# A change to a kernel

A Trainium2 kernel in Tile. Each change is traced through the code before it is run; then its result is given, and at the end why.

## The kernel

This version passes the check below.

~~~python
from contextlib import ExitStack
import concourse.bass as bass
import concourse.tile as tile
from concourse import mybir
from concourse.bass import ts
from concourse.masks import make_identity
from concourse._compat import with_exitstack
F32 = mybir.dt.float32
BF16 = mybir.dt.bfloat16
I32 = mybir.dt.int32
U32 = mybir.dt.uint32
AF = mybir.ActivationFunctionType
ALU = mybir.AluOpType
AX = mybir.AxisListType
PSUM = bass.MemoryType.PSUM
P = 128
L = 256
TB = 512
NSEQ = TB // L
NTT = TB // P
NGR = 2
SL = 256
BIG = 3.0e38
RSQRT = float(0x5F3759DF)
@with_exitstack
def tile_layers(
    ctx: ExitStack,
    tc: tile.TileContext,
    xT: bass.AP,
    wvT: bass.AP,
    bv: bass.AP,
    woT: bass.AP,
    bo: bass.AP,
    w_x: bass.AP,
    w_dt: bass.AP,
    b_dt: bass.AP,
    a_log: bass.AP,
    d_skip: bass.AP,
    w_so: bass.AP,
    b_so: bass.AP,
    gate_w: bass.AP,
    w1: bass.AP,
    w2: bass.AP,
    outT: bass.AP,
):
    nc = tc.nc
    NTOK = xT.shape[1]
    NE, _, FF = w1.shape
    NFC = FF // P
    R = w_dt.shape[0]
    NS = a_log.shape[1]
    GT = NTOK // NGR
    GB = GT // TB
    GN = GT // P
    NJ = (2 * GT + NE * (SL - 1)) // SL
    SC = SL // P
    W = P + 1
    NSL = NJ * SL
    const = ctx.enter_context(tc.tile_pool(name="const", bufs=1))
    res = ctx.enter_context(tc.tile_pool(name="res", bufs=2))
    wk = ctx.enter_context(tc.tile_pool(name="wk", bufs=2))
    sm = ctx.enter_context(tc.tile_pool(name="sm", bufs=2))
    fp = ctx.enter_context(tc.tile_pool(name="fp", bufs=3))
    sp = ctx.enter_context(tc.tile_pool(name="sp", bufs=2))
    ps = ctx.enter_context(tc.tile_pool(name="ps", bufs=1, space=PSUM))
    def matmul(out, lhsT, rhs, start=True, stop=True):
        nc.tensor.matmul(out=out, lhsT=lhsT, rhs=rhs, start=start, stop=stop)
    def bank(tag, name, shape=(P, TB)):
        return ps.tile(list(shape), F32, tag=tag, name=name)
    def load(name, shape, src, engine):
        t = const.tile(shape, F32, tag=name, name=name)
        engine.dma_start(out=t, in_=src)
        return t
    def load_x(b):
        t = wk.tile([P, TB], F32, tag="xT", name=f"xT_{b}", bufs=4)
        nc.sync.dma_start(out=t, in_=xT[:, ts(b, TB)])
        return t
    wv_s = load("wv_s", [P, P], wvT, nc.scalar)
    wo_s = load("wo_s", [P, P], woT, nc.scalar)
    xT_s = {b: load_x(b) for b in range(4)}
    bv_s = load("bv_s", [P, 1], bv, nc.scalar)
    bo_s = load("bo_s", [P, 1], bo, nc.scalar)
    gw_s = load("gw_s", [P, NE], gate_w, nc.scalar)
    wx_s = load("wx_s", [P, R + 2 * NS], w_x, nc.scalar)
    wdt_s = load("wdt_s", [R, P], w_dt, nc.scalar)
    bdt_s = load("bdt_s", [P, 1], b_dt, nc.scalar)
    na_s = load("na_s", [P, NS], a_log, nc.scalar)
    dsk_s = load("dsk_s", [P, 1], d_skip, nc.scalar)
    wso_s = load("wso_s", [P, P], w_so, nc.scalar)
    bso_s = load("bso_s", [P, 1], b_so, nc.scalar)
    ident = const.tile([P, P], F32, tag="ident", name="ident")
    make_identity(nc, ident)
    def filled(name, shape, value, dtype=F32):
        t = const.tile(shape, dtype, tag=name, name=name)
        nc.gpsimd.memset(t, value)
        return t
    ones_d = filled("ones_d", [P, P], 1.0 / P)
    blank = filled("blank", [P, SC, W], 0.0)
    nc.gpsimd.iota(
        blank[:, :, P : P + 1].bitcast(U32), pattern=[[0, SC], [0, 1]], base=2 * GT,
        channel_multiplier=0,
    )
    onesb = filled("onesb", [P, P], 1.0, BF16)
    before = const.tile([P, P], BF16, tag="before", name="before")
    nc.gpsimd.affine_select(
        out=before, in_=onesb, pattern=[[1, P]], compare_op=ALU.is_gt, fill=0.0, base=0,
        channel_multiplier=-1,
    )
    rank = const.tile([P, GN, NE], F32, tag="rank", name="rank")
    for e in range(NE):
        nc.gpsimd.memset(rank[:, :, e : e + 1], float(NE - e))
    tcarry = filled("tcarry", [P, NE, GN], 1.0)
    nc.gpsimd.memset(tcarry[:, :, 0:1], 0.0)
    tileno = const.tile([1, NJ, NE], F32, tag="tileno", name="tileno")
    nc.gpsimd.iota(
        tileno, pattern=[[1, NJ], [0, NE]], base=0, channel_multiplier=0,
        allow_small_or_imprecise_dtypes=True,
    )
    goal = const.tile([P, 2, GN], U32, tag="goal", name="goal")
    nc.gpsimd.iota(goal, pattern=[[1, 2], [2 * P, GN]], base=0, channel_multiplier=2)
    one_c = filled("one_c", [P, 1], 1.0)
    lneps = filled("lneps", [P, 1], 13.815510557964274)
    ones_l = filled("ones_l", [P, L], 1.0)
    decay = []
    for i in range(2):
        t = const.tile([P, 2, NSEQ, L], F32, tag=f"decay{i}", name=f"decay{i}")
        nc.gpsimd.memset(t[:, :, :, 0:1], 0.0)
        decay.append(t)
    slots = [
        [tc.dram_tile([NSL, W], F32, name=f"slots{k}_{g}") for k in range(2)] for g in range(NGR)
    ]
    ys = [tc.dram_tile([2 * GT, P], F32, name=f"ys_{g}") for g in range(NGR)]
    def clear(g, k):
        nc.sync.dma_start(
            out=slots[g][k - 1].rearrange("(j p c) w -> p j (c w)", p=P, c=SC),
            in_=blank.rearrange("p c w -> p (c w)").unsqueeze(1).to_broadcast([P, NJ, SC * W]),
        )
    clear(0, 1)
    pt = bank("t", "wvt_p")
    nc.tensor.transpose(pt[:, 0:P], wv_s, ident)
    wv_t = wk.tile([P, P], F32, tag="wtmp", name="wv_t")
    nc.vector.tensor_copy(wv_t, pt[:, 0:P])
    pw = bank("h", "watt_p")
    matmul(pw[:, 0:P], wv_t, wo_s)
    wvo = wk.tile([P, P], F32, tag="wtmp", name="wvo")
    nc.vector.tensor_copy(wvo, pw[:, 0:P])
    centre = wk.tile([P, P], F32, tag="wtmp", name="centre")
    nc.gpsimd.tensor_tensor(centre, ident, ones_d, ALU.subtract)
    pw = bank("t", "wcen_p")
    matmul(pw[:, 0:P], centre, wvo)
    iw = const.tile([P, 2, P], F32, tag="iw", name="iw")
    nc.gpsimd.tensor_copy(iw[:, 0, :], ident)
    nc.vector.tensor_copy(iw[:, 1, :], pw[:, 0:P])
    pb = bank("h", "batt_p")
    bvw = wk.tile([P, P], F32, tag="wtmp", name="bvw")
    nc.vector.tensor_copy(bvw, bv_s.to_broadcast([P, P]))
    bow = wk.tile([P, P], F32, tag="wtmp", name="bow")
    nc.vector.tensor_copy(bow, bo_s.to_broadcast([P, P]))
    matmul(pb[:, 0:P], bvw, wo_s, True, False)
    matmul(pb[:, 0:P], bow, ident, False, True)
    batt = const.tile([P, P], F32, tag="batt", name="batt")
    nc.vector.tensor_copy(batt, pb[:, 0:P])
    st = [dict() for _ in range(NGR)]
    for g in range(NGR):
        st[g]["x"] = res.tile([P, GN, P], F32, tag="x", name=f"x_{g}")
        st[g]["stats"] = res.tile([P, GN, 6], F32, tag="stats", name=f"stats_{g}")
    def rows(tag, name):
        return res.tile([P, GN, P], F32, tag=tag, name=name, bufs=3)
    def rstd_of(stats, n, name):
        def small(tag):
            return sm.tile([P, n], F32, tag=f"{tag}{n}", name=f"{tag}_{name}")
        mean, d, v = small("mean"), small("dif"), small("var")
        nc.vector.tensor_tensor(d, stats[:, :, 1], stats[:, :, 4], ALU.subtract)
        nc.vector.tensor_tensor(v, stats[:, :, 2], stats[:, :, 5], ALU.add)
        nc.vector.scalar_tensor_tensor(d, d, 0.25, d, ALU.mult, ALU.mult)
        nc.vector.tensor_scalar(v, v, 1.0 / P, 1e-5, ALU.mult, ALU.add)
        nc.vector.tensor_tensor(v, v, d, ALU.add)
        r, t = small("rstd"), small("rt")
        nc.vector.tensor_scalar(
            r.bitcast(I32), v.bitcast(I32), -0.5, RSQRT, ALU.mult, ALU.add
        )
        for _ in range(3):
            nc.vector.tensor_tensor(t, r, r, ALU.mult)
            nc.vector.scalar_tensor_tensor(t, t, -0.5, v, ALU.mult, ALU.mult)
            nc.vector.scalar_tensor_tensor(r, t, 1.5, r, ALU.add, ALU.mult)
        nc.vector.tensor_tensor(mean, stats[:, :, 1], stats[:, :, 4], ALU.add)
        nc.vector.scalar_tensor_tensor(mean, mean, -0.5, r, ALU.mult, ALU.mult)
        return r, mean
    def statistics(g, lo, n):
        for t in range(lo, lo + n):
            nc.vector.bn_stats(out=st[g]["stats"][:, t, :], in_=st[g]["x"][:, t, :])
    def normalize(out, g, lo, n, r, m):
        for t in range(n):
            nc.scalar.activation(
                out[:, t, :], st[g]["x"][:, lo + t, :], AF.Identity,
                bias=m[:, t : t + 1], scale=r[:, t : t + 1],
            )
    def transposed(x, lo, tag, name):
        pt = bank(tag, name)
        for t in range(NTT):
            nc.tensor.transpose(pt[:, ts(t, P)], x[:, lo + t, :], ident)
        return pt
    def attention(g, half):
        s = st[g]
        n = 2 * NTT
        lo = half * n
        pas = []
        for i in range(2):
            b = g * GB + 2 * half + i
            if b + 4 < NTOK // TB and b not in xT_s:
                xT_s[b] = load_x(b)
            xt = xT_s.pop(b)
            pa = bank("BC"[i], f"pa_{b}", [P, NTT, 2, P])
            for t in range(NTT):
                matmul(pa[:, t], xt[:, ts(t, P)], iw)
            pas.append(pa)
            if b + 4 < NTOK // TB:
                xT_s[b + 4] = load_x(b + 4)
        yield
        sts = sm.tile([P, n, 6], F32, tag="sts", name=f"sts_{g}_{half}")
        for t in range(n):
            nc.vector.bn_stats(out=sts[:, t, :], in_=pas[t // NTT][:, t % NTT, 0, :])
        r, _ = rstd_of(sts, n, f"a{g}_{half}")
        for t in range(n):
            nc.vector.scalar_tensor_tensor(
                s["x"][:, lo + t, :], pas[t // NTT][:, t % NTT, 1, :], r[:, t : t + 1], batt,
                ALU.mult, ALU.add,
            )
        for i in range(2):
            x = s["x"][:, lo + i * NTT : lo + (i + 1) * NTT, :]
            nc.vector.tensor_tensor(x, x, pas[i][:, :, 0, :], ALU.add)
        yield
        yield from gate(g, half, 1)
    def gate(g, half, k):
        s = st[g]
        n = 2 * NTT
        lo = half * n
        if half == 0:
            s["lg"] = res.tile([P, GN, NE], F32, tag="lg", name=f"lg{k}_{g}")
            s["xn"] = rows("u", f"xn{k}_{g}")
        statistics(g, lo, n)
        r, m = rstd_of(s["stats"][:, lo : lo + n, :], n, f"f{k}_{g}_{half}")
        for i in range(2):
            at = lo + i * NTT
            normalize(s["xn"][:, at : at + NTT, :], g, at, NTT, r[:, ts(i, NTT)], m[:, ts(i, NTT)])
            yield
            pt = transposed(s["xn"], at, "t", f"xnT{k}_{g}_{half}_{i}")
            xnT = wk.tile([P, TB], F32, tag="xnT", name=f"xnTs{k}_{g}_{half}_{i}")
            nc.scalar.copy(xnT, pt)
            yield
            lp = bank("t", f"lp{k}_{g}_{half}_{i}", [P, NTT, NE])
            for t in range(NTT):
                matmul(lp[:, t, :], xnT[:, ts(t, P)], gw_s)
            nc.vector.tensor_copy(s["lg"][:, at : at + NTT, :], lp)
            yield
    def route(g, k):
        s = st[g]
        def small(tag, width=NE, dtype=F32):
            return sm.tile([P, GN, width], dtype, tag=tag, name=f"{tag}{k}_{g}")
        def wide(t):
            return t.to_broadcast([P, GN, NE])
        lg = s["lg"]
        ohs, tops = [], []
        for i in range(2):
            top, at, oh = small(f"top{i}", 1), small(f"at{i}", 1), small(f"oh{i}")
            nc.vector.tensor_reduce(top, lg, AX.X, ALU.max)
            nc.vector.tensor_tensor(oh, lg, wide(top), ALU.is_equal)
            nc.vector.tensor_tensor(oh, oh, rank, ALU.mult)
            nc.vector.tensor_reduce(at, oh, AX.X, ALU.max)
            nc.vector.tensor_tensor(oh, rank, wide(at), ALU.is_equal)
            if i == 0:
                rest = small("rest")
                nc.vector.scalar_tensor_tensor(rest, oh, -BIG, lg, ALU.mult, ALU.add)
                lg = rest
            ohs.append(oh)
            tops.append(top)
        both = small("both", dtype=BF16)
        nc.vector.tensor_tensor(both, ohs[0], ohs[1], ALU.add)
        pc = bank("s", f"pc{k}_{g}", [P, 2, GN, NE])
        matmul(pc[:, 0], before, both)
        matmul(pc[:, 1], onesb, both)
        yield
        p1, p2 = small("p1", 1), small("p2", 1)
        nc.vector.tensor_tensor(p2, tops[1], tops[0], ALU.subtract)
        nc.scalar.activation(p2, p2, AF.Exp)
        def by_expert(tag, width=GN, dtype=F32):
            return sm.tile([P, NE, width], dtype, tag=tag, name=f"{tag}{k}_{g}")
        tot, cum = by_expert("tot"), by_expert("cum")
        nc.vector.tensor_copy(tot, pc[:, 1].rearrange("p t e -> p e t"))
        nc.vector.tensor_tensor_scan(
            cum.rearrange("p e t -> p (e t)"), tcarry.rearrange("p e t -> p (e t)"),
            tot.rearrange("p e t -> p (e t)"), 0.0, ALU.mult, ALU.add,
        )
        ni = by_expert("ni", 1, I32)
        nc.vector.tensor_scalar(ni, cum[:, :, GN - 1 : GN], float(SL - 1), None, ALU.add)
        nc.vector.tensor_scalar(ni, ni, 8, None, ALU.arith_shift_right)
        nt, ends = by_expert("nt", 1), by_expert("ends", 1)
        nc.vector.tensor_copy(nt, ni)
        nc.vector.tensor_tensor_scan(
            ends.rearrange("p e o -> p (e o)"), ones_l[:, :NE],
            nt.rearrange("p e o -> p (e o)"), 0.0, ALU.mult, ALU.add,
        )
        starts = by_expert("starts", 1)
        nc.vector.tensor_tensor(starts, ends, nt, ALU.subtract)
        nc.vector.tensor_tensor(cum, cum, tot, ALU.subtract)
        off = by_expert("off")
        nc.vector.scalar_tensor_tensor(
            off, starts.to_broadcast([P, NE, GN]), float(SL), cum, ALU.mult, ALU.add
        )
        slot = small("slot")
        nc.vector.tensor_tensor(slot, pc[:, 0], off.rearrange("p e t -> p t e"), ALU.add)
        s["idx"] = []
        for i in range(2):
            m, f, u = small("m"), small("sf", 1), small(f"idx{i}", 1, U32)
            nc.vector.tensor_tensor(m, ohs[i], slot, ALU.mult)
            nc.vector.tensor_reduce(f, m, AX.X, ALU.add)
            nc.vector.tensor_copy(u, f)
            s["idx"].append(u)
        nc.vector.tensor_scalar(p1, p2, 1.0, None, ALU.add)
        nc.vector.reciprocal(p1, p1)
        nc.vector.tensor_tensor(p2, p2, p1, ALU.mult)
        s["p"] = (p1, p2)
        yield
        over = sm.tile([1, NJ, NE], F32, tag="over", name=f"over{k}_{g}")
        ej = sm.tile([1, NJ], F32, tag="ej", name=f"ej{k}_{g}")
        s["eji"] = sm.tile([1, NJ], I32, tag="eji", name=f"eji{k}_{g}")
        def tile_experts():
            nc.vector.tensor_tensor(
                over, ends[0:1].rearrange("p e o -> p o e").to_broadcast([1, NJ, NE]), tileno,
                ALU.is_le,
            )
            nc.vector.tensor_reduce(ej, over, AX.X, ALU.add)
            nc.vector.tensor_scalar(s["eji"], ej, float(NE - 1), None, ALU.min)
        key = f"in{k}_{g}"
        for b in range(GB):
            lo = b * NTT
            for i in range(2):
                r = wk.tile([P, NTT, W], F32, tag="row", name=f"row{k}_{g}_{b}_{i}", bufs=4)
                nc.vector.tensor_tensor(
                    r[:, :, 0:P], s["xn"][:, lo : lo + NTT, :],
                    s["p"][i][:, lo : lo + NTT, :].to_broadcast([P, NTT, P]), ALU.mult,
                )
                nc.vector.tensor_copy(
                    r[:, :, P : P + 1].bitcast(U32), goal[:, i, lo : lo + NTT].unsqueeze(2)
                )
                for t in range(NTT):
                    inst = nc.gpsimd.indirect_dma_start(
                        out=slots[g][k - 1],
                        out_offset=bass.IndirectOffsetOnAxis(ap=s["idx"][i][:, lo + t, :], axis=0),
                        in_=r[:, t, :],
                        in_offset=None,
                    )
                    tc.declare_no_dep(inst.ins, group=key, reason="a slot has one token")
                    tc.add_to_no_dep_group(key, inst.ins)
                    if t % 2:
                        yield
            if b == 0:
                tile_experts()
    def experts(g, k, alone):
        s = st[g]
        xin = slots[g][k - 1].rearrange("(j p c) w -> j p c w", p=P, c=SC)
        key = f"out{k}_{g}"
        live = {}
        def fetch(j):
            n = f"{k}_{g}_{j}"
            e = nc.sync.value_load(s["eji"][0:1, j : j + 1], min_val=0, max_val=NE - 1)
            w1t = fp.tile([P, FF], F32, tag="w1t", name=f"w1t{n}")
            nc.sync.dma_start(out=w1t, in_=w1[bass.ds(e, 1)].rearrange("o d f -> d (o f)"))
            w2t = fp.tile([P, NFC, P], F32, tag="w2t", name=f"w2t{n}")
            nc.sync.dma_start(
                out=w2t, in_=w2[bass.ds(e, 1)].rearrange("o (c p) d -> p (o c) d", p=P)
            )
            xs = fp.tile([P, SC, W], F32, tag="xs", name=f"xs{n}", bufs=5)
            nc.sync.dma_start(out=xs, in_=xin[j])
            live[j] = dict(w1=w1t, w2=w2t, xs=xs)
        def enter(j):
            v, n = live[j], f"{k}_{g}_{j}"
            pt = bank("t", f"xsT{n}", [P, SL])
            for c in range(SC):
                nc.tensor.transpose(pt[:, ts(c, P)], v["xs"][:, c, 0:P], ident)
            v["xsT"] = fp.tile([P, SL], F32, tag="xsT", name=f"xsTs{n}", bufs=2)
            if alone:
                nc.vector.tensor_copy(v["xsT"], pt)
            else:
                nc.scalar.copy(v["xsT"], pt)
        def up(j, half):
            v, n = live[j], f"{k}_{g}_{j}"
            if half == 0:
                v["h"] = fp.tile([P, NFC, SL], F32, tag="h", name=f"h{n}", bufs=2)
            if not alone:
                ph = bank("h", f"ph{n}_{half}", [P, 2, SL])
            elif half == 0:
                v["ph"] = bank("BC"[j % 2], f"ph{n}", [P, NFC, SL])
                ph = v["ph"][:, 0:2]
            else:
                ph = v["ph"][:, 2:4]
            for i in range(2):
                matmul(ph[:, i], v["w1"][:, ts(2 * half + i, P)], v["xsT"])
            h = v["h"][:, 2 * half : 2 * half + 2]
            if alone and half:
                nc.vector.tensor_scalar(h, ph, 0.0, None, ALU.max)
            else:
                nc.scalar.activation(h, ph, AF.Relu)
        def down(j, half):
            v, n = live[j], f"{k}_{g}_{j}"
            if half == 0:
                v["py"] = bank("y", f"py{n}", [P, SL])
            for c in (2 * half, 2 * half + 1):
                matmul(v["py"], v["w2"][:, c, :], v["h"][:, c], c == 0, c == NFC - 1)
            if half:
                v["yT"] = fp.tile([P, SL], F32, tag="yT", name=f"yT{n}", bufs=2)
                nc.scalar.copy(v["yT"], v["py"])
        def leave(j):
            v, n = live.pop(j), f"{k}_{g}_{j}"
            pt = bank("t" if not alone else "h", f"yr{n}", [P, SC, P])
            for c in range(SC):
                nc.tensor.transpose(pt[:, c], v["yT"][:, ts(c, P)], ident)
            yr = fp.tile([P, SC, P], F32, tag="yr", name=f"yrs{n}")
            if alone:
                nc.vector.tensor_copy(yr, pt)
            else:
                nc.scalar.copy(yr, pt)
            for c in range(SC):
                inst = nc.gpsimd.indirect_dma_start(
                    out=ys[g],
                    out_offset=bass.IndirectOffsetOnAxis(
                        ap=v["xs"][:, c, P : P + 1].bitcast(U32), axis=0
                    ),
                    in_=yr[:, c, :],
                    in_offset=None,
                    bounds_check=2 * GT - 1,
                    oob_is_err=False,
                )
                tc.declare_no_dep(inst.ins, group=key, reason="a row has one slot")
                tc.add_to_no_dep_group(key, inst.ins)
        fetch(0)
        fetch(1)
        enter(0)
        up(0, 0)
        yield
        up(0, 1)
        yield
        for j in range(NJ):
            if j + 2 < NJ:
                fetch(j + 2)
            if j + 1 < NJ:
                enter(j + 1)
            yield
            if j >= 1:
                leave(j - 1)
            yield
            if j + 1 < NJ:
                up(j + 1, 0)
            yield
            down(j, 0)
            yield
            if j + 1 < NJ:
                up(j + 1, 1)
            yield
            down(j, 1)
            yield
        leave(NJ - 1)
        yield
    def collect(g, k, b):
        y = wk.tile([P, NTT, 2, P], F32, tag="yy", name=f"yy{k}_{g}_{b}")
        nc.sync.dma_start(
            out=y.rearrange("p t i d -> p t (i d)"),
            in_=ys[g].rearrange("(t p i) d -> p t (i d)", p=P, i=2)[
                :, b * NTT : (b + 1) * NTT
            ],
        )
        x = st[g]["x"][:, b * NTT : (b + 1) * NTT, :]
        nc.vector.tensor_tensor(x, x, y[:, :, 0, :], ALU.add)
        nc.vector.tensor_tensor(x, x, y[:, :, 1, :], ALU.add)
    sel = const.tile([96, 2 * NS, P], BF16, tag="sel", name="sel")
    def mixer_weights():
        for q in range(3):
            nc.gpsimd.tensor_copy(
                sel[32 * q : 32 * q + 32],
                ident[:32, :32].unsqueeze(2).to_broadcast([32, 2 * NS, P]),
            )
        nc.scalar.activation(na_s, na_s, AF.Exp)
        nc.vector.tensor_scalar(ha_s, na_s, -0.5, None, ALU.mult)
        nc.vector.tensor_scalar(na_s, na_s, -1.0, None, ALU.mult)
        pt = bank("t", "wxr_p")
        nc.tensor.transpose(pt[0:R, 0:P], wx_s[:, 0:R], ident)
        wxr = wk.tile([R, P], F32, tag="wtmp", name="wxr")
        nc.vector.tensor_copy(wxr, pt[0:R, 0:P])
        pw = bank("t", "wd_p")
        matmul(pw[:, 0:P], wxr, wdt_s)
        nc.vector.tensor_copy(wd_s, pw[:, 0:P])
        nc.vector.tensor_scalar(wsd_s, wso_s, dsk_s, None, ALU.mult)
        nc.vector.tensor_scalar(wso_s, wso_s, 0.5, None, ALU.mult)
    ha_s = const.tile([P, NS], F32, tag="ha_s", name="ha_s")
    wd_s = const.tile([P, P], F32, tag="wd_s", name="wd_s")
    wsd_s = const.tile([P, P], F32, tag="wsd_s", name="wsd_s")
    def before_ssm(g):
        s = st[g]
        for b in range(GB):
            collect(g, 1, b)
            statistics(g, b * NTT, NTT)
            yield
        r, m = rstd_of(s["stats"], GN, f"s_{g}")
        u_all = rows("u", f"u_{g}")
        s["u"] = u_all.rearrange("p (b t) d -> p b (t d)", b=GB)
        s["delta"] = sp.tile([P, GB, TB], F32, tag="delta", name=f"delta_{g}")
        s["pieces"] = []
        yield
        for b2 in range(GB // 2):
            z = sp.tile([P, 2, TB], F32, tag="z", name=f"z_{g}_{b2}", bufs=1)
            lt = sp.tile([P, 2, TB], F32, tag="lt", name=f"lt_{g}_{b2}", bufs=1)
            for i in range(2):
                b = 2 * b2 + i
                lo = b * NTT
                xn = wk.tile([P, NTT, P], F32, tag="xnT", name=f"xns_{g}_{b}")
                normalize(xn, g, lo, NTT, r[:, lo : lo + NTT], m[:, lo : lo + NTT])
                yield
                pt = transposed(xn, 0, "t", f"uT_{g}_{b}")
                u = s["u"][:, b, :]
                nc.scalar.copy(u, pt)
                yield
                dp = bank("t", f"dp_{g}_{b}")
                matmul(dp, wd_s, u)
                nc.scalar.activation(s["delta"][:, b, :], dp, AF.Relu, bias=bdt_s)
                nc.scalar.activation(z[:, i, :], dp, AF.Abs, bias=bdt_s)
                yield
                bc = bank("t", f"bcr_{g}_{b}", [2 * NS, TB])
                matmul(bc, wx_s[:, R : R + 2 * NS], u)
                pcs = sp.tile([96, TB], BF16, tag="pieces", name=f"pieces_{g}_{b}", bufs=GB + 2)
                r1 = sp.tile([2 * NS, TB], F32, tag="r1", name=f"r1_{g}_{b}", bufs=1)
                p2 = sp.tile([2 * NS, TB], BF16, tag="p2", name=f"p2_{g}_{b}", bufs=1)
                nc.scalar.copy(pcs[0:32], bc)
                nc.vector.tensor_tensor(r1, bc, pcs[0:32], ALU.subtract)
                nc.scalar.copy(p2, r1)
                nc.vector.tensor_tensor(pcs[64:96], r1, p2, ALU.subtract)
                nc.scalar.copy(pcs[32:64], p2)
                s["pieces"].append(pcs)
                yield
            nc.scalar.activation(z, z, AF.Exp, scale=-1.0)
            nc.scalar.activation(lt, z, AF.Ln, bias=one_c)
            d = s["delta"][:, 2 * b2 : 2 * b2 + 2, :]
            nc.gpsimd.tensor_tensor(d, d, lt, ALU.add)
            nc.vector.tensor_scalar(lt, z, 1.0, -1.0, ALU.add, ALU.add)
            nc.gpsimd.tensor_tensor(z, z, lt, ALU.subtract)
            nc.gpsimd.tensor_tensor(d, d, z, ALU.add)
            yield
    def ssm(g):
        s = st[g]
        pairs = [(b, n) for b in range(GB) for n in range(0, NS, 2)]
        blocks, live = {}, {}
        def begin(b):
            delta, u = s["delta"][:, b, :], s["u"][:, b, :]
            later = sp.tile([P, NSEQ, L + 1], F32, tag="later", name=f"later_{g}_{b}")
            nc.gpsimd.memset(later[:, :, L : L + 1], 0.0)
            for q in range(NSEQ):
                nc.vector.tensor_tensor_scan(
                    later[:, q, 0:L][:, ::-1], ones_l, delta[:, ts(q, L)][:, ::-1], 0.0,
                    ALU.mult, ALU.add,
                )
            du = sp.tile([P, TB], F32, tag="du", name=f"du_{g}_{b}")
            nc.gpsimd.tensor_tensor(du, delta, u, ALU.mult)
            blocks[b] = dict(later=later, du=du, delta=delta.rearrange("p (s l) -> p s l", l=L))
        def curves(i):
            b, n = pairs[i]
            v = blocks[b]
            a = decay[i % 2]
            th = sp.tile([P, 2, TB], F32, tag="th", name=f"th_{g}_{b}_{n}", bufs=3)
            for k in range(2):
                nc.scalar.activation(
                    a[:, k, :, 1:L], v["delta"][:, :, 1:L], AF.Exp, scale=na_s[:, n + k : n + k + 1]
                )
                nc.scalar.activation(
                    th[:, k, :].rearrange("p (s l) -> p s l", l=L), v["later"][:, :, 1 : L + 1],
                    AF.Tanh, bias=lneps, scale=ha_s[:, n + k : n + k + 1],
                )
            live[i] = dict(a=a, th=th)
        def spread(i, tag, off):
            b, n = pairs[i]
            p = bank(tag, f"{tag}_{g}_{b}_{n}", [P, 2, TB])
            for k in range(2):
                matmul(p[:, k, :], sel[:, off + n + k, :], s["pieces"][b])
            live[i][tag] = p
        def weigh(i):
            b, n = pairs[i]
            v = live[i]
            v["w"] = sp.tile([P, 2, TB], F32, tag="w", name=f"w_{g}_{b}_{n}")
            du = blocks[b]["du"].unsqueeze(1).to_broadcast([P, 2, TB])
            nc.vector.tensor_tensor(v["w"], du, v["B"], ALU.mult)
        def scan(i):
            v = live[i]
            w = v["w"].rearrange("p k t -> p (k t)")
            nc.vector.tensor_tensor_scan(
                w, v["a"].rearrange("p k s l -> p (k s l)"), w, 0.0, ALU.mult, ALU.add
            )
        def read(i):
            v = live[i]
            nc.vector.scalar_tensor_tensor(v["th"], v["th"], 1.0, v["C"], ALU.add, ALU.mult)
            nc.gpsimd.tensor_tensor(v["th"], v["th"], v["w"], ALU.mult)
        def add(i):
            b, n = pairs[i]
            v = live.pop(i)
            if n == 0:
                blocks[b]["so"] = bank("s", f"so_{g}_{b}")
                matmul(blocks[b]["so"], wsd_s, s["u"][:, b, :], True, False)
            for k in range(2):
                matmul(blocks[b]["so"], wso_s, v["th"][:, k, :], False, n + k == NS - 1)
        def end(b):
            so = blocks.pop(b)["so"]
            sos = sp.tile([P, NTT, P], F32, tag="sos", name=f"sos_{g}_{b}")
            nc.scalar.activation(
                sos.rearrange("p t d -> p (t d)"), so, AF.Identity, bias=bso_s
            )
            yield
            pt = transposed(sos, 0, "t", f"soT_{g}_{b}")
            x = s["x"][:, b * NTT : b * NTT + NTT, :]
            nc.vector.tensor_tensor(x, x, pt.rearrange("p (t d) -> p t d", d=P), ALU.add)
            yield
            if b % 2:
                yield from gate(g, b // 2, 2)
        tails = []
        N = len(pairs)
        begin(0)
        curves(0)
        spread(0, "B", 0)
        spread(0, "C", NS)
        weigh(0)
        for i in range(N):
            b, n = pairs[i]
            if n == NS - 4 and b + 1 < GB:
                begin(b + 1)
            if i + 1 < N:
                curves(i + 1)
                spread(i + 1, "B", 0)
            yield
            scan(i)
            if tails:
                next(tails[0], None)
            if i >= 1:
                add(i - 1)
                if pairs[i - 1][1] == NS - 2:
                    tails = [end(pairs[i - 1][0])]
            yield
            read(i)
            if i + 1 < N:
                spread(i + 1, "C", NS)
            yield
            if i + 1 < N:
                weigh(i + 1)
            if tails:
                next(tails[0], None)
            yield
        for t in tails:
            yield from t
        add(N - 1)
        yield from end(GB - 1)
    def finish(g):
        for b in range(GB):
            collect(g, 2, b)
            pt = transposed(st[g]["x"], b * NTT, "th"[b % 2], f"oT_{g}_{b}")
            o = wk.tile([P, TB], F32, tag="xnT", name=f"oTs_{g}_{b}")
            nc.scalar.copy(o, pt)
            nc.sync.dma_start(out=outT[:, ts(g * GB + b, TB)], in_=o)
            yield
    def together(main, side=None, rate=1.0):
        due = 0.0
        for _ in main:
            due += rate
            while side is not None and due >= 1.0:
                next(side, None)
                due -= 1.0
    def chain(*gens):
        for gen in gens:
            yield from gen
    def do(f, *a):
        f(*a)
        yield
    E = mybir.EngineType
    with tc.manual_schedule(engines={E.PE, E.DVE, E.Activation, E.SP}):
        together(chain(attention(0, 0), attention(0, 1)))
        together(route(0, 1), chain(do(clear, 1, 1), attention(1, 0), attention(1, 1)), 1.0)
        together(
            experts(0, 1, True),
            chain(route(1, 1), do(mixer_weights), do(clear, 0, 2), do(clear, 1, 2)), 0.5,
        )
        e1 = experts(1, 1, False)
        together(before_ssm(0), e1, 1.0)
        together(ssm(0), e1, 1.0)
        together(e1)
        together(before_ssm(1), route(0, 2), 1.0)
        e2 = experts(0, 2, False)
        together(ssm(1), e2, 1.1)
        together(e2)
        together(route(1, 2), finish(0), 0.3)
        together(experts(1, 2, True))
        together(finish(1))
def kernel(**inputs):
    import numpy as np
    import concourse.bacc as bacc
    from concourse.bass_utils import run_bass_kernel_spmd
    a = {k.removeprefix("L0_"): np.asarray(v) for k, v in inputs.items()}
    x = a["attn_a_x"]
    b, l, d = x.shape
    heads = 16
    wv = a["attn_a_w_in"].reshape(heads, 3, d // heads, d)[:, 2].reshape(d, d)
    bv = a["attn_a_b_in"].reshape(heads, 3, d // heads)[:, 2].reshape(d, 1)
    laid = {
        "xT": x.reshape(b * l, d).T,
        "wvT": wv.T,
        "bv": bv,
        "woT": a["attn_a_w_out"].T,
        "bo": a["attn_a_b_out"].reshape(d, 1),
        "w_x": a["attn_b_W_x"],
        "w_dt": a["attn_b_W_dt"],
        "b_dt": a["attn_b_b_dt"].reshape(d, 1),
        "a_log": a["attn_b_A_log"],
        "d_skip": a["attn_b_D"].reshape(d, 1),
        "w_so": a["attn_b_W_out"],
        "b_so": a["attn_b_b_out"].reshape(d, 1),
        "gate_w": a["ffn_gate_w"],
        "w1": a["ffn_w1"],
        "w2": a["ffn_w2"],
    }
    nc = bacc.Bacc("TRN2", target_bir_lowering=False, num_devices=1)
    arrays, args = {}, []
    for name, v in laid.items():
        v = np.ascontiguousarray(v)
        arrays[f"in_{name}"] = v
        args.append(
            nc.dram_tensor(f"in_{name}", v.shape, mybir.dt.from_np(v.dtype), kind="ExternalInput").ap()
        )
    args.append(nc.dram_tensor("out_T", (d, b * l), F32, kind="ExternalOutput").ap())
    with tile.TileContext(nc) as tc:
        tile_layers(tc, *args)
    r = run_bass_kernel_spmd(nc, [arrays], core_ids=[0])
    return np.ascontiguousarray(r.results[0]["out_T"].T).reshape(b, l, d)
~~~

## The check

Each version is built for the chip and then run in the instruction-level simulator with its race detector on. The run must end, and the outputs must be finite and agree with the reference within bounds. A version can fail by a data race, a semaphore race, a deadlock, NaN or inf, wrong values, a read of memory that it has not written, or a refusal by the build. The simulator fills memory that was never written with NaN and refuses most reads of bytes that still belong to an earlier tile. Tile gives a tile its slot at its first write; tiles of one tag take their slots in the order in which the code first writes them, while other ready work may be reordered; a deadlock over slots is found when the kernel is built.

## Change 1, to the kernel above

~~~diff
--- before.py
+++ after.py
@@ -676,20 +676,26 @@
         yield
     E = mybir.EngineType
     with tc.manual_schedule(engines={E.PE, E.DVE, E.Activation, E.SP}):
-        together(chain(attention(0, 0), attention(0, 1)))
-        together(route(0, 1), chain(do(clear, 1, 1), attention(1, 0), attention(1, 1)), 1.0)
-        together(
-            experts(0, 1, True),
-            chain(route(1, 1), do(mixer_weights), do(clear, 0, 2), do(clear, 1, 2)), 0.5,
+        first = attention(0, 0)
+        next(first)
+        next(first)
+        side = attention(0, 1)
+        together(chain(first, do(clear, 1, 1)), side, 1.0)
+        together(side)
+        side = chain(
+            attention(1, 0), attention(1, 1), route(1, 1), do(mixer_weights), do(clear, 0, 2),
+            do(clear, 1, 2),
         )
-        e1 = experts(1, 1, False)
-        together(before_ssm(0), e1, 1.0)
-        together(ssm(0), e1, 1.0)
-        together(e1)
-        together(before_ssm(1), route(0, 2), 1.0)
-        e2 = experts(0, 2, False)
-        together(ssm(1), e2, 1.1)
-        together(e2)
+        together(route(0, 1), side, 0.7)
+        together(experts(0, 1, True), side, 0.5)
+        together(side)
+        side = chain(experts(1, 1, False), before_ssm(1))
+        together(before_ssm(0), side, 1.2)
+        together(ssm(0), side, 1.3)
+        together(side)
+        side = chain(route(0, 2), experts(0, 2, False))
+        together(ssm(1), side, 1.4)
+        together(side)
         together(route(1, 2), finish(0), 0.3)
         together(experts(1, 2, True))
         together(finish(1))
~~~

### Trace

1. The diff has one hunk, in the `manual_schedule` block. No instruction, shape or operand changes; only the trace order of the generators.
 - a. `first = attention(0, 0)` is advanced twice, then interleaved with `attention(0, 1)` at rate 1.0; `clear(1, 1)` follows `first`. Touches banks "B", "C", "t", tags `xT`, `sts`, the `sm` tags with n=8, `s["xn"]`, `s["lg"]`, `s["stats"]`.
 - b. One side chain (`attention(1,0)`, `attention(1,1)`, `route(1,1)`, `mixer_weights`, clears) runs beside `route(0,1)` at 0.7 and beside `experts(0,1,True)` at 0.5, then drains. Touches "B", "C", "h", "t", "s", tag `u`.
 - c. `chain(experts(1,1,False), before_ssm(1))` runs beside `before_ssm(0)` at 1.2 and `ssm(0)` at 1.3. Touches `ys[1]`, tags `u` (bufs 3), `delta` (2), `pieces` (GB+2), `z`, `lt`.
 - d. `chain(route(0,2), experts(0,2,False))` runs beside `ssm(1)` at 1.4. Touches bank "s", `slots[0][1]`.

2. Sizes. PSUM with bufs=1: t, h, y, s take one bank each; B and C take two each (`[P, NTT, 2, P]` = 4 KiB): 8 banks, one slot per tag. NS = 16 (`ident[:32, :32]` broadcast to `2 * NS`); FF = 512 (`ph[:, 2:4]`). NTOK and NE are not printed. `attention(g, 1)` reads blocks 2, 3 and x rows 8..15, and `gate(g, b // 2, 2)` runs per pair, so GB = 4, GN = 16, GT = 2048. For NE = 8, NJ = (4096 + 2040)//256 = 23; the counts below use that.

3. Hunk a. After two `next(first)`, pa_0 and pa_1 have had their last reads traced (`tensor_tensor(x, x, pas[i][:, :, 0, :])`). The first main step runs `gate(0,0,1)` to its first yield and sets `s["lg"]`, `s["xn"]`. Side step 1 then writes pa_2, pa_3 into B and C, whose readers are earlier on DVE. Side step 3 enters `gate(0,1,1)` with `s["xn"]` already set. Is a "t" tile held across a yield? `pt = transposed(...)` is followed by `nc.scalar.copy(xnT, pt)` before the yield, and `lp` by its `tensor_copy`. No hold. `rstd8`/`mean8`, bufs 2: f1_0_0 lives to main step 4; a0_1 is written and read within side step 2; f1_0_1 is written in side step 3 and needs a0_1's or an older slot. Live count is f1_0_0 plus f1_0_1 = 2, which fits. The xT loads follow the same block order.

4. Hunk b, counting. `attention` yields 2 + 6 = 8 times. `route` yields 2 + GB·2·2 = 18 times. At 0.7, due reaches 18 × 0.7 = 12.6, so 12 side steps run. Steps 1–8 finish `attention(1,0)`. Step 9 runs the pa matmuls of `attention(1,1)`; step 10 runs bn_stats, the `scalar_tensor_tensor` and the last adds that read `pas`; steps 11, 12 are in the gate. So pa_6 and pa_7 are fully read in trace order before `experts(0,1,True)` writes `bank("BC"[j % 2], ...)`. The suspicion of a B/C cycle needs fewer than 10 side steps; 12 closes it. In the old order 18 steps covered it wholly.

5. Beside `experts(0,1,True)` the remaining gate steps use only "t" within a step, as do `enter` and `mixer_weights`. `route(1,1)` takes "s" for `pc` across one yield; experts never uses "s". The `sm` tags of route have bufs 2, and `route(0,1)` has finished. `eji` for group 0 and group 1 fill two slots. Experts yields 2 + 6·23 + 1 = 141, about 70 side steps; the remaining side is 4 + 18 + 3 = 25, and `together(side)` drains any rest. `clear(1,1)` is traced before the scatter into `slots[1][0]`. Tag `u`: xn1_0, xn1_1 live, two of three.

6. Hunk c, when does `before_ssm(1)` start? `before_ssm(0)` yields 4 + 1 + 2·(8+1) = 23, giving 27 side steps (27.6). `together` resets due. `ssm(0)` has N = 4·8 = 32 pairs at 4 yields. Experts needs 141 − 27 = 114 more steps: 114/1.3 ≈ 88 main yields, i = 21, block 2. So `before_ssm(1)` is traced while `ssm(0)` is in blocks 2–3, after the last `leave` into `ys[1]`, since the chain orders them. Its 23 steps take about 18 main yields, ending near i = 26.

7. Tag `pieces`, bufs 6. Group 0 holds four; those of block 0 are last read by `spread(7, "C")`, traced at i = 6, and those of block 1 by `spread(15, "C")`, traced at i = 14. Group 1 needs four: two free slots plus two released. Group 1's steps: the collects take side steps 115–118, rstd 119, pieces at 123, 127, 132, 136, i.e. main yields ≈ 95, 98, 102, 105. All come after block 1's release. Five live at most; it fits. With larger NJ the start only moves later. `delta`: delta_0 and delta_1, two of two. `z`, `lt`, `r1`, `p2` with bufs 1: `before_ssm(0)` is finished, so they are free.

8. Tag `u`, bufs 3. Order: xn1_0, xn1_1, u_0, then xn2_0 from `gate(0,0,2)`, started in `end(1)` after i = 16, then u_1. At that point xn1_0 and xn1_1 are released (routes finished). Live: u_0, xn2_0, u_1 = 3. Next is xn2_1 in `ssm(1)`, after u_0's last read in `add(N - 1)`. It fits exactly. If u_1 came first the count is the same three.

9. Tag `xnT`, bufs 2, new neighbours: `xns` of `before_ssm(1)` is held over one yield (normalize, then transposed), `xnTs` of the tail gate is held over one yield. Each generator holds one at a time: two slots. The tail advances twice per i from i = 16/17; `end` plus gate needs 8 advances plus. Tail `end(1)` is replaced at i = 24 by `end(2)`; from i = 16 (second call) through i = 24 (first call) it gets 16 advances, and this is independent of the side. `rstd16` s_0 is dead; `stats` is per group.

10. Hunk d, bank "s". `so_1_0` is opened in `add(0)` at i = 1 and held for the block. `route(0,2)` writes `pc` in "s" and reads it in its second step. After main yield 1 due = 1.4: side step 1 writes `pc` (`matmul(pc[:, 0], before, both)`). After yield 2, due = 0.4 + 1.4 = 1.8: side step 2 reads `pc[:, 1]` and `pc[:, 0]`. At i = 0 there is no `add`. `add(0)` comes after yield 5, so `pc` is released first. `so_0_3` was read by `end(3)` before. No cycle.

11. `s["lg"]`, `s["xn"]` of group 0, k = 2: `ssm(0)` finishes with `yield from end(GB - 1)` and `gate(0,1,2)` before hunk d. `lg` bufs 2: lg2_0, later lg2_1. `experts(0,2,False)` uses t, h, y, leaving B, C, s to `ssm`. `clear(0,2)` was traced in hunk b. `eji` k=2 reuses a slot of finished experts. `together(side)` drains before `finish(0)` collects `ys[0]`; `collect(0,1)` read it long before. In hunk c, `before_ssm(1)` no longer runs beside `route(0,2)`, removing no dependency.

12. Weighing. No new operand, no new space. Every producer is traced ahead of its consumer, and every slot count fits: B/C at 12 ≥ 10 steps, `u` at 3 of 3, `pieces` at 5 of 6. The riskiest new access is `pc` in bank "s" at the start of `ssm(1)`, closed by `if i >= 1: add(i - 1)`, which falls after both route steps. The residual risk is a slot deadlock from sizes not printed. The forecast is a pass.

Verdict before the run: it passes the check (chance of passing: 85 in 100).

### Result

The version passed the check.

## Why change 1 passed

A near version read memory that it had not written, or went out of bounds:

~~~text
RuntimeError: Attempt to read data for sbuf tensor lg1_0_246 (id: 59) accessed memory that's partially uninitialized
~~~

From that version to this one:

~~~diff
--- before.py
+++ after.py
@@ -680,10 +680,14 @@
         next(first)
         next(first)
-        together(chain(first, do(clear, 1, 1)), attention(0, 1), 1.0)
-        together(route(0, 1), chain(attention(1, 0), attention(1, 1)), 0.7)
-        together(
-            experts(0, 1, True),
-            chain(route(1, 1), do(mixer_weights), do(clear, 0, 2), do(clear, 1, 2)), 0.5,
+        side = attention(0, 1)
+        together(chain(first, do(clear, 1, 1)), side, 1.0)
+        together(side)
+        side = chain(
+            attention(1, 0), attention(1, 1), route(1, 1), do(mixer_weights), do(clear, 0, 2),
+            do(clear, 1, 2),
         )
+        together(route(0, 1), side, 0.7)
+        together(experts(0, 1, True), side, 0.5)
+        together(side)
         side = chain(experts(1, 1, False), before_ssm(1))
         together(before_ssm(0), side, 1.2)
~~~

The rule comes from the code: `together` advances the side generator only `rate` times per yield of `main`, then stops, so whatever the side has not reached is never traced unless the caller keeps the generator and advances it again.

In the near version's hunk, `attention(0, 1)` ran beside `chain(first, do(clear, 1, 1))`. That chain yields 6 + 1 = 7 times, but `attention` yields 2 + 6 = 8 times. The eighth step holds the last `nc.vector.tensor_copy(s["lg"][:, at : at + NTT, :], lp)`, for rows 12..15. It was never issued, and `route(0, 1)` then ran `tensor_reduce(top, lg, AX.X, ALU.max)` over all 16 rows. This matches the message: `lg1_0_246`, "partially uninitialized". The message does not name the reading instruction, so that reduce is the likely reader.

Here `side = attention(0, 1)` is kept and `together(side)` drains that step before `route(0, 1)`.

The near version also cut `chain(attention(1, 0), attention(1, 1))` after 12 of its 16 steps (18 × 0.7 = 12.6). That would leave group 1's `lg` incomplete; this failure was not run. The single side chain carries those steps on beside `experts(0, 1, True)`, ahead of `route(1, 1)`.

In the original kernel, both attentions of group 0 were the main chain, and 18 yields covered group 1's 16 steps. The pass shows nothing about the chip.

The trace in hindsight. No step named the deciding line. Step 3 never counted 7 main yields against 8 side steps, so it missed the drain before `route(0, 1)`. Step 12 named `pc` as the riskiest access instead. Step 4's count of 12 is right.

False: step 8 puts the last read of `u_0` in `add(N - 1)`. `add` reads `s["u"]` only where `n == 0`, so the last read is in `add(24)`, traced at i = 25; the count of three slots still holds. Step 9's 8 advances are right: `end` plus gate has 2 + 6 = 8 yields. Step 9's "`end(1)`... 16 advances" holds.

Steps 2, 5, 6 and 7 rested on the unprinted NE = 8 and NJ = 23. The pass settles step 12's doubt about a slot deadlock.

To carry over. When generators are interleaved at a rate and the driver drops the side when the main ends, count main yields × rate against the side's yields. Check that any shortfall is drained or carried on before the first reader of what the side writes.
